# A change to a kernel

A Trainium2 kernel in raw Bass. Each change is traced through the code before it is run; then its result is given, and at the end why.

## The inputs

From the reference program:

~~~python
kernel_name = 'mk_perceiver_d2_seqx_r2_59c0d2'
~~~

The reference program's inputs, by name, type and shape:

~~~text
x: float32 [8, 128, 512]
ctx_1024: float32 [8, 2048, 512]
L0_xattn_key_down: float32 [8, 512, 64]
L0_xattn_query_down: float32 [8, 512, 64]
L0_xattn_query_down_bias: float32 [8, 1, 64]
L0_xattn_value_down: float32 [8, 512, 128]
L0_xattn_value_up: float32 [8, 128, 512]
L0_attn_Wq: float32 [512, 1024]
L0_attn_Wk: float32 [512, 1024]
L0_attn_Wv: float32 [512, 512]
L0_attn_Wo: float32 [512, 512]
L0_attn_lambda_q1: float32 [32]
L0_attn_lambda_k1: float32 [32]
L0_attn_lambda_q2: float32 [32]
L0_attn_lambda_k2: float32 [32]
L0_attn_gamma: float32 [512]
L0_attn_beta: float32 [512]
L0_ffn_Wq: float32 [512, 512]
L0_ffn_Wk: float32 [512, 512]
L0_ffn_Wv: float32 [512, 512]
L0_ffn_Wo: float32 [512, 512]
L0_ffn_g1: float32 [512]
L0_ffn_b1: float32 [512]
L0_ffn_g2: float32 [512]
L0_ffn_b2: float32 [512]
L0_ffn_Wg: float32 [512, 8]
L0_ffn_W1: float32 [8, 512, 256]
L0_ffn_W2: float32 [8, 256, 512]
L1_xattn_Wq: float32 [512, 512]
L1_xattn_bq: float32 [512]
L1_xattn_Wk: float32 [512, 512]
L1_xattn_bk: float32 [512]
L1_xattn_Wv: float32 [512, 512]
L1_xattn_bv: float32 [512]
L1_xattn_Wo: float32 [512, 512]
L1_xattn_bo: float32 [512]
L1_attn_Wq: float32 [512, 512]
L1_attn_Wk: float32 [512, 512]
L1_attn_Wv: float32 [512, 512]
L1_attn_Wo: float32 [512, 512]
L1_attn_bo: float32 [512]
L1_attn_proj: float32 [16, 128, 32]
L1_ffn_Win: float32 [512, 64]
L1_ffn_bin_: float32 [64]
L1_ffn_W1: float32 [64, 16]
L1_ffn_b1: float32 [64, 16]
L1_ffn_W2: float32 [64, 16]
L1_ffn_b2: float32 [64]
L1_ffn_Wout: float32 [64, 512]
L1_ffn_bout: float32 [512]
~~~

## The kernel

This version passes the check below. Parts that the changes do not touch are left out, as marked.

~~~python
import math
from contextlib import ExitStack
import concourse.bass as bass
from concourse import mybir
F32 = mybir.dt.float32
I32 = mybir.dt.int32
U32 = mybir.dt.uint32
ALU = mybir.AluOpType
ACT = mybir.ActivationFunctionType
AX = mybir.AxisListType
P = 128
B = 8
D = 512
DC = D // P
NK = 2048
CH = 512
NCH = NK // CH
# ... lines 18 to 26 left out
    def bank(self, key):
        return self.banks[self.at[key] % len(self.banks)]
    def count(self, turn, key):
        return turn * self.n + self.at[key] + 1
# ... lines 31 to 38 left out
        for key in order:
            done[by(key)] = self.number[key] = done.get(by(key), 0) + 1
    def bank(self, key):
        return self.banks[self.at[key] % len(self.banks)]
    def count(self, key):
        return self.number[key]
# ... lines 45 to 51 left out
class Chain:
    def __init__(self, engine, sem, per_turn=0, turn=0):
        self.engine, self.sem, self.per_turn, self.base, self.n = engine, sem, per_turn, turn * per_turn, 0
# ... lines 55 to 58 left out
    def hold(self):
        self.engine.sem_inc(self.sem, 1)
# ... lines 61 to 66 left out
    def sb(self, name, shape, dtype=F32):
        return self.ctx.enter_context(self.nc.sbuf_tensor(f"{self.phase}_{name}", shape, dtype))
    def ps(self, name, shape, dtype=F32):
        return self.ctx.enter_context(self.nc.psum_tensor(f"{self.phase}_{name}", shape, dtype))
    def sem(self, name):
        return self.ctx.enter_context(self.nc.semaphore(f"{self.phase}_{name}"))
# ... lines 73 to 94 left out
class RowStats:
    def __init__(self, s, name):
        self.stats, self.mv = s.sb(name + "_stats", [P, B, 6]), s.sb(name + "_mv", [P, B, 2])
        self.var, self.half = s.sb(name + "_var", [P, B]), s.sb(name + "_half", [P, B])
# ... lines 99 to 106 left out
    def finish(self, nc, link, batches):
        cols = slice(batches[0], batches[-1] + 1)
        var, half, tmp, y = self.var[:, cols], self.half[:, cols], self.tmp[:, cols], self.rstd[:, cols]
# ... lines 110 to 122 left out
def load(engine, dst, src, sem):
    engine.dma_start(dst, src.rearrange("(c p) n -> p c n", p=P)).then_inc(sem, 16)
# ... lines 125 to 136 left out
def wait_tiles(engine, turn, rings, fill, *reads):
    need = {}
    for key in (fill, *reads):
        ring = next(r for r in rings if key in r.at)
        count = ring.at[key] + 1 + (len(ring.banks) if key is not fill else 0)
        need[ring.out] = (ring.n, max(count, need.get(ring.out, (0, 0))[1]))
    for sem, (per_turn, count) in need.items():
        engine.wait_ge(sem, turn * per_turn + count)
def swishmax_context(nc, x_dram, x_sb, ident, ident_dram, ready, ctx_dram, ctx_t_dram, a, ahead, early):
    H, A, C = 8, 64, 128
# ... lines 147 to 175 stand in the diff
        neg_max, total, factor, scale = (s.sb(n, [P, 2, HG, NCH]) for n in ("neg_max", "total", "factor", "scale"))
        row_min, row_sum = s.sb("row_min", [P, HG]), s.sb("row_sum", [P, HG])
        bank = [s.ps(f"bank{n}", [P, CH]) for n in range(2)]
# ... lines 179 to 190 stand in the diff
        maxed = s.sem("maxed")
        exped = s.sem("exped")
        weighted = s.sem("weighted")
        summed = s.sem("summed")
        spread_out = s.sem("spread_out")
# ... lines 196 to 202 stand in the diff
            return attended[i // 2][:, i % 2]
        def side(which, c, k, m):
            if which in (S1, S2, S4):
# ... lines 206 to 301 stand in the diff
                    a22 = context[:, c, 2:4, 2 * P:]
                    s1, s2, s4 = (sides[:, c, n] for n in range(3))
# ... lines 304 to 327 stand in the diff
                    what, u = t[0], t[1]
                    e = u % 2
                    if what == "exp":
                        c, r = t[2], t[3]
                        n = u * NCH + c
                        act.wait_ge(maxed, n * HG + r + 1)
                        nc.scalar.activation(xes[:, n % XES, r, :], score[r][:], ACT.Exp, bias=neg_max[:, e, r, c:c + 1]).then_inc(exped, 1)
                    elif what == "abs":
# ... lines 336 to 344 stand in the diff
                    elif what == "values":
# ... lines 346 to 356 stand in the diff
                        nc.scalar.copy(weights_t[:, n % 2, B11:B21 + 1], ring.bank(t)[:].rearrange("p (j k q) -> p j k q", k=2, q=P)).then_inc(out_a, 1)
            @block.vector
            def _(dve):
                link = Chain(dve, chain)
                for t in dve_steps:
                    what, u = t[0], t[1]
                    e = u % 2
                    if what == "max":
                        c, r = t[2], t[3]
                        dve.wait_ge(scored, (u * NCH + c) * HG + r + 1)
                        nc.vector.tensor_reduce(neg_max[:, e, r, c:c + 1], score[r][:], AX.X, ALU.max, negate=True).then_inc(maxed, 1)
                    elif what == "weigh":
# ... lines 369 to 371 left out
                        nc.vector.tensor_tensor(xe, xe, score[r][:], ALU.mult).then_inc(weighted, 1)
                    elif what == "combine":
                        dve.wait_ge(maxed, (u + 1) * NCH * HG)
                        link(nc.vector.tensor_reduce(row_min[:], neg_max[:, e], AX.X, ALU.min))
                        nc.vector.tensor_tensor(scale[:, e], row_min[:].unsqueeze(2).broadcast_to([P, HG, NCH]), neg_max[:, e],
                                                ALU.subtract).then_inc(spread_out, 1)
                        dve.wait_ge(summed, (u + 1) * NCH * HG)
# ... lines 379 to 384 left out
                    elif what == "scale":
                        c = t[2]
                        slot = (u * NCH + c) % XES
                        for r in range(HG):
                            nc.vector.tensor_scalar(xes[:, slot, r, :], xes[:, slot, r, :], scale[:, e, r, c:c + 1], None,
                                                    ALU.mult).then_inc(scaled, 1)
# ... lines 391 to 404 stand in the diff
                        else:
                            dve.wait_ge(x_loaded, 16 * (B - 1))
                        rows_of_x.take(nc, link, range(u, B if u else 1), x_sb)
                    elif what == "norm":
                        rows_of_x.apply(nc, hidden[:], u, x_sb).then_inc(normed_x, 1)
                    else:
                        dve.wait_ge(full_d, ring.count(t))
                        if what == "turned":
                            n = u * NCH + t[2]
                            w = weights_t[:, n % 2]
                            b12, b22 = (ring.bank(t)[:, 2 * h * P:2 * (h + 1) * P].rearrange("p (k q) -> p k q", q=P) for h in range(2))
                            link(nc.vector.tensor_copy(w[:, B22], b22))
                            dve.wait_ge(out_a, ring.count(("turned", u, t[2], 0)))
                            nc.vector.tensor_tensor(w[:, T1], b12, w[:, B11], ALU.subtract)
                            link(nc.vector.tensor_tensor(w[:, T3], w[:, B22], b12, ALU.subtract))
                            dve.sem_inc(out_d, 1)
                            link(nc.vector.tensor_tensor(w[:, T2], w[:, B22], w[:, T1], ALU.subtract))
# ... lines 422 to 428 stand in the diff
                            dve.wait_ge(w_loaded["query"], 16 * 2)
                            last = nc.vector.tensor_tensor(queries_t[:, e], ring.bank(t)[:].rearrange("p (m q) -> p m q", q=P),
                                                           q_bias[:].unsqueeze(2).broadcast_to([P, NG, P]), ALU.add)
                        elif what == "output":
                            b = u // NG
                            if u % NG:
                                dve.wait_ge(out_d, ring.count(("output", u - 1)))
                            last = nc.vector.tensor_tensor(x_sb[:, b, :], x_sb[:, b, :], ring.bank(t)[:], ALU.add)
                        last.then_inc(out_d, 1)
            @block.tensor
            def _(pe):
                def evicted(key):
                    pe.wait_ge(ring.out_of(key), ring.count(key))
                for t in pe_steps:
                    what, u = t[0], t[1]
                    b, g = divmod(u, NG)
# ... lines 445 to 458 stand in the diff
                        c = t[2]
                        n = u * NCH + c
                        evicted(("turned", u, c, 0))
                        pe.wait_ge(combined, n + 1)
                        pe.wait_ge(sided, b * NCH + c + 1)
                        if c == 0 and u:
                            pe.wait_ge(values_out_a, u)
                            pe.wait_ge(values_out_d, u)
# ... lines 467 to 472 left out
                        last.then_inc(attended_chunk, 1)
                        continue
                    before = ring.before(t)
# ... lines 476 to 500 stand in the diff
                        pe.wait_ge(ready, 16)
                        for c in range(DC):
                            last = nc.tensor.transpose(bank_t[:, c * P:(c + 1) * P], hidden[:, c * P:(c + 1) * P], ident[:])
                    elif what == "query":
                        evicted(("hidden", u))
                        pe.wait_ge(w_loaded["query"], 16 * 2)
                        for m in range(NG):
                            for c in range(DC):
                                last = nc.tensor.matmul(bank_t[:, m * P:(m + 1) * P], w_query[:, c, m * P:(m + 1) * P], hidden_t[:, c, :],
                                                        start=c == 0, stop=c == DC - 1)
# ... lines 511 to 517 stand in the diff
class Ahead:
    def __init__(self, s, ctx_t_dram, w_dram, dram):
        self.stream = s.sb("stream", [P, NCH, DC, CH])
        self.w = s.sb("w", [P, DC, D])
        self.ctx_t_dram, self.w_dram, self.dram = ctx_t_dram, w_dram, dram
        self.w_loaded = s.sem("w_loaded")
# ... lines 524 to 529 left out
    def load(self, engine, j):
        b, c = AHEAD[j]
        engine.dma_start(self.stream[:, j % 2], self.ctx_t_dram[b * NCH + c]
                         .rearrange("(t p) k -> p t k", p=P)).then_inc(self.landed[j % 2], 16)
    def store(self, engine, j):
        engine.dma_start(self.dram[j], self.staged[:, j % 2].rearrange("p g k d -> p (g k d)")).then_inc(self.stored[j % 2], 16)
def token_attention(nc, phase, x_sb, source, ident, a, twin, finish, ahead, chunks, early):
    H, HD = 16, 32
    STREAMS = 2 if twin else 1
    DQ = STREAMS * D
    QT = DQ // P
    SR = P // HD
    SETS = QT // SR
    NG = H // SR
    SCALE = 1.0 / math.sqrt(HD)
    LAMBDA_INIT = 0.8 - 0.6 * math.exp(-0.3 * (12 - 1))
    with ExitStack() as ctx:
# ... lines 547 to 549 left out
        hidden = s.sb("hidden", [P, 2, D])
        hidden_t = s.sb("hidden_t", [P, 2, DC, P])
        queries_t = s.sb("queries_t", [P, 2, QT, P])
        keys_t = s.sb("keys_t", [P, 2, QT, P])
# ... lines 554 to 563 left out
        total = s.sb("total", [P, 2, SR, SR])
# ... lines 565 to 571 left out
        score = [s.ps(f"score{r}", [P, CH]) for r in range(SR)]
        loaded = s.sem("loaded")
        w_loaded, w_loads = s.sem("w_loaded"), 16 * (3 if twin else 4)
        normed_x = s.sem("normed_x")
        full_a, out_a = s.sem("full_a"), s.sem("out_a")
        full_d, out_d = s.sem("full_d"), s.sem("out_d")
# ... lines 578 to 595 left out
        spare = [("ahead", j, k) for j in chunks for k in range(DC)]
# ... lines 597 to 640 left out
        pe_steps = [x for t in range(B + 2) for x in pe_slot(t)]
        act_steps = [x for t in range(B + 2) for x in act_slot(t)]
        dve_steps = [("norm", 0)] + [x for t in range(B + 2) for x in dve_slot(t)]
        pool_steps = [("norm", 0)] * (not twin) + [x for t in range(B + 2) for x in pool_slot(t)]
        BY_SCALAR = {("query", 0), ("query", 1), ("value", 0), ("turned", 0), ("turned", 2)} | {("ahead", k) for k in range(DC)}
        tiles = [t for t in pe_steps if t[0] != "score"]
# ... lines 647 to 649 left out
        with nc.Block() as block:
            @block.sync
            def _(sp):
# ... lines 653 to 662 left out
                for j in chunks:
                    if j + 2 < len(AHEAD):
                        sp.wait_ge(full_a, ring_a.count(0, ("ahead", j, DC - 1)))
                        ahead.load(sp, j + 2)
                    sp.wait_ge(out_a, ring_a.landed(0, ("ahead", j, DC - 1)))
                    ahead.store(sp, j)
            @block.scalar
            def _(act):
                act.sem_inc(out_a, 2)
# ... lines 672 to 674 left out
                for t in act_steps:
# ... lines 676 to 689 left out
                    act.wait_ge(full_a, ring_a.count(0, t))
# ... lines 691 to 701 left out
                    last.then_inc(out_a, 1)
            @block.vector
            def _(dve):
                dve.sem_inc(out_d, 2)
# ... lines 706 to 724 left out
                for t in dve_steps:
# ... lines 726 to 757 left out
                    dve.wait_ge(full_d, ring_d.count(0, t))
# ... lines 759 to 800 left out
            def _(pe):
                def evicted(key):
                    r = ring_a if key in ring_a.at else ring_d
                    pe.wait_ge(r.out, r.landed(0, key))
                for t in pe_steps:
                    what, b, n = t
                    if what == "score":
# ... lines 808 to 812 left out
                        for i in range(SR):
                            for r in range(SR):
                                rows = slice(r * HD, (r + 1) * HD)
# ... lines 816 to 866 left out
def experts(nc, x_sb, mid, ident, a, ahead, chunks, later):
    E, F = 8, 256
    TURNS = 2
    NB = B // TURNS
    FT = E * F // P
    FE = F // P
    with ExitStack() as ctx:
# ... lines 874 to 881 left out
        inner_t = s.sb("inner_t", [P, FT, NB * P])
# ... lines 883 to 902 left out
        full_a, out_a = s.sem("full_a"), s.sem("out_a")
        full_d, out_d = s.sem("full_d"), s.sem("out_d")
# ... lines 905 to 911 left out
        spare = [("ahead", j, k) for j in chunks for k in range(DC)]
# ... lines 913 to 1051 left out
                            wait_tiles(pe, i, (ring_a, ring_d), t, ("inner", e * FE), ("inner", e * FE + 1))
# ... lines 1053 to 1057 left out
def softmax_context(nc, x_sb, ident, a, ahead, own, later):
    H, HD = 16, 32
    HG = P // HD
    NG = H // HG
    NU = B * NG
    SCALE = 1.0 / math.sqrt(HD)
    KEYS, VALUES, EXPS = 8, 10, 6
    with ExitStack() as ctx:
# ... lines 1066 to 1070 left out
        context_t = ahead.stream
        keys_t = s.sb("keys_t", [P, KEYS, CH])
# ... lines 1073 to 1075 left out
        queries_t = s.sb("queries_t", [P, 2, NG, P])
        heads_t = s.sb("heads_t", [P, 2, NG, P])
        hidden = s.sb("hidden", [P, D])
        hidden_t = s.sb("hidden_t", [P, DC, P])
        rows_of_x = RowStats(s, "x")
        neg_max, total, factor, scale = (s.sb(n, [P, 2, HG, NCH]) for n in ("neg_max", "total", "factor", "scale"))
        row_min, row_sum = s.sb("row_min", [P, HG]), s.sb("row_sum", [P, HG])
        bank = [s.ps(f"bank{n}", [P, CH]) for n in range(3)]
        attended = s.ps("attended", [P, P])
        score = [s.ps(f"score{r}", [P, CH]) for r in range(HG)]
        loaded = s.sem("loaded")
        w_loaded = {"k": own.loaded["k"], "q": own.loaded["q"], "v": ahead.w_loaded, "o": s.sem("loaded_o")}
        normed_x = s.sem("normed_x")
        ctx_t_landed = own.ctx_t_landed
        full_a, out_a = s.sem("full_a"), s.sem("out_a")
        full_d, out_d = s.sem("full_d"), s.sem("out_d")
# ... lines 1092 to 1097 left out
        attended_chunk, heads_out = s.sem("attended_chunk"), s.sem("heads_out")
# ... lines 1099 to 1101 left out
        LAG = NCH + 1
# ... lines 1103 to 1115 left out
        def act_step(n):
            u, c = divmod(n, NCH)
            out = [("exp", u, c, r) for r in range(HG)] * (u < NU)
            out += [("turned", u - 1, c, r) for r in range(HG) if turned_by_scalar(u - 1, c, r)] * (1 <= u <= NU)
            return out + [("value", u + 1, c)] * (u + 1 < NU and (u + 1, c) not in load_no) + [("factor", u)] * (c == NCH - 1 and u < NU)
        def dve_step(n):
            u, c = divmod(n, NCH)
            b, g = divmod(u, NG)
            out = [("max", u, c, r) for r in range(HG)] * (u < NU) + [("key", u + 1, c)] * (u + 1 < NU)
            out += [("turned", u - 1, c, r) for r in range(HG) if not turned_by_scalar(u - 1, c, r)] * (1 <= u <= NU)
            if c < NCH - 1:
                out += [("scale", u - 1, c + 1)] * (1 <= u <= NU)
            else:
                out += [("combine", u), ("scale", u, 0)] * (u < NU)
            out += [("heads", (n - LAG) // NCH)] * (n - LAG >= 0 and (n - LAG) % NCH == NCH - 1)
            out += [("norm", b + 1)] * (g == 1 and c == 0 and b + 1 < B)
            out += [("later", b - 1)] * (g == 1 and c == 2 and b >= 1)
            out += [("hidden", b + 1)] * (g == 2 and c == 1 and b + 1 < B) + [("query", b + 1)] * (g == 2 and c == 2 and b + 1 < B)
            return out + [("output", b - 1)] * (g == 1 and c == 1 and b >= 1)
        STEPS = NU * NCH + LAG
        first_tiles = [(what, 0, c) for c in range(NCH) for what in ("key", "value") if what == "key" or (0, c) not in load_no]
        pe_steps = first_tiles + [("hidden", 0), ("query", 0)] + [t for n in range(STEPS) for t in pe_step(n)] + [("output", B - 1)]
        act_steps = first_tiles + [t for n in range(STEPS) for t in act_step(n)]
        dve_steps = [("norm", 0), ("hidden", 0), ("query", 0)]
        dve_steps += [t for n in range(STEPS) for t in dve_step(n)] + [("output", B - 1)]
        ring = SharedRing(bank, [t for t in pe_steps if t[0] not in ("score", "attend")],
                          {"a": full_a, "d": full_d}, {"a": out_a, "d": out_d},
                          lambda t: "a" if t[0] == "value" or t in first_tiles or t[0] == "turned" and turned_by_scalar(*t[1:]) else "d")
# ... lines 1144 to 1265 left out
                def evicted(key):
                    pe.wait_ge(ring.out_of(key), ring.count(key))
# ... lines 1268 to 1345 left out
def kernel_attention(nc, x_sb, ident, a, own, later):
    H, HD, M = 16, 32, 128
    HG = P // HD
    NG = H // HG
# ... lines 1350 to 1358 left out
        hidden = s.sb("hidden", [P, 2, D])
# ... lines 1360 to 1372 left out
        bank = [s.ps(f"bank{n}", [P, CH]) for n in range(4)]
        score = [s.ps(f"score{r}", [P, CH]) for r in range(HG)]
        bias_loaded, grouped = s.sem("bias_loaded"), s.sem("grouped")
        w_loaded = own.loaded
        ones_set = s.sem("ones_set")
        normed_x = s.sem("normed_x")
        full_a, out_a = s.sem("full_a"), s.sem("out_a")
        full_d, out_d = s.sem("full_d"), s.sem("out_d")
# ... lines 1381 to 1414 left out
        pe_steps = [x for t in range(B + 2) for x in pe_slot(t)]
        act_steps = [x for t in range(B + 2) for x in act_slot(t)]
        dve_steps = [("norm", 0)] + [x for t in range(B + 2) for x in dve_slot(t)]
        BY_SCALAR = {("value", 0), ("features_t", 0), ("features_t", 2), ("hidden", 0), ("num", 0), ("sums", 1)}
        ring = SharedRing(bank, [t for t in pe_steps if t[0] != "score"], {"a": full_a, "d": full_d}, {"a": out_a, "d": out_d},
                          lambda t: "a" if (t[0], t[2]) in BY_SCALAR else "d")
# ... lines 1421 to 1544 left out
                def evicted(key):
                    pe.wait_ge(ring.out_of(key), ring.count(key))
# ... lines 1547 to 1623 left out
class NetWeights:
    M, INNER = 64, 16
# ... lines 1626 to 1635 left out
        self.rows = RowStats(s, "x")
# ... lines 1637 to 1639 left out
    def load(self, sp):
        a, M = self.a, self.M
        sp.wait_ge(self.zeroed, 1)
        for half in range(2):
            rows = slice(half * M, (half + 1) * M)
            units_of = slice(half * self.UNITS, (half + 1) * self.UNITS)
            sp.dma_start(self.w_in[:, :, rows], a["Win"].rearrange("(c p) m -> p c m", p=P)).then_inc(self.loaded, 16)
            sp.dma_start(self.bias_in[rows, :], a["bin"].unsqueeze(1)).then_inc(self.loaded, 16)
            for dst, name in ((self.w1, "W1"), (self.b1, "b1"), (self.w2, "W2")):
                sp.dma_start(dst[rows, :], a[name][:, units_of]).then_inc(self.loaded, 16)
            sp.dma_start(self.w_out[rows, :], a["Wout"]).then_inc(self.loaded, 16)
        sp.dma_start(self.b2[0:M, :], a["b2"].unsqueeze(1)).then_inc(self.loaded, 16)
        sp.dma_start(self.bias_out[:], broadcast(a["bout"])).then_inc(self.loaded, 16)
def scalar_nets(nc, x_sb, out_dram, ident, own):
    TURNS = 2
    NB = B // TURNS
# ... lines 1656 to 1658 left out
        hidden = s.sb("hidden", [P, B, D])
# ... lines 1660 to 1668 left out
        full_a, out_a = s.sem("full_a"), s.sem("out_a")
        full_d, out_d = s.sem("full_d"), s.sem("out_d")
        set_up, relued, summed, stored = s.sem("set_up"), s.sem("relued"), s.sem("summed"), s.sem("stored")
# ... lines 1672 to 1769 left out
        self.stream, self.ctx_t_dram = ahead.stream, ctx_t_dram
        self.dram = {n: a["w" + n] for n in "kq"}
        self.loaded = {n: s.sem("context_loaded_" + n) for n in "kq"}
        self.ctx_t_landed = [s.sem(f"ctx_t_landed{c}") for c in range(NCH)]
    def load_context_t(self, engine, b, c):
        engine.dma_start(self.stream[:, c], self.ctx_t_dram[b * NCH + c]
                         .rearrange("(t p) k -> p t k", p=P)).then_inc(self.ctx_t_landed[c], 16)
# ... lines 1777 to 1782 left out
        self.rows = RowStats(s, "features")
    def load(self, sp, name):
        load(sp, self.w[name], self.a["w" + name], self.loaded[name])
# ... lines 1786 to 1795 left out
        ahead = Ahead(Space(nc, ctx, "ahead"), t["context_t"], t["L1_xattn_Wv"], ahead_dram)
# ... lines 1797 to 1827 left out
    context = a.pop("ctx_1024")
# ... lines 1829 to 1854 left out
~~~

## The check

Each version is built for the chip and then run in the instruction-level simulator with its race detector on. The run must end, and the outputs must be finite and agree with the reference within bounds. A version can fail by a data race, a semaphore race, a deadlock, NaN or inf, wrong values, a read of memory that it has not written, or a refusal by the build. The simulator fills memory that was never written with NaN and refuses most reads of bytes that still belong to an earlier tile. The race detector takes semaphore waits and drains, with what follows from them, as order. Queue order serves between TensorE's matmuls and transposes, except in the row-tile case below; on another engine it does not order a compute instruction's write after an earlier compute instruction's read, whatever the distance. It also counts as data races, when nothing orders them, two engines on one PSUM bank and 32-partition quadrant, reads included; two matmuls from different row tiles of one tiling mode into one bank and quadrant; and two Pool instructions in which different Q7 cores both read or both write the same 16 partitions, the cores being counted from each operand's start partition. A wait on an engine's compute instruction covers its earlier compute instructions. Most reads of SBUF or PSUM bytes last written under another tensor's name are refused, padding included.

## Change 1, to the kernel above

~~~diff
--- before.py
+++ after.py
@@ -147,29 +147,36 @@
     HG = P // A
     NG = H // HG
     NU = B * NG
-    KEYS, XES = 6, 5
+    NQ = NU // 2
+    ODD_KEYS, XES = 5, 5
     A11, A12, A22, S1, S2, S3, S4 = range(7)
     B11, B21, B22, T1, T3, T2, T4 = range(7)
     PRODUCTS = ((A11, B11), (A12, B21), (S4, B22), (S1, T1), (S3, T3), (S2, T2), (A22, T4))
+    P1, P2, P3, P5, P7, P6, P4 = range(7)
+    KEY_TILES = ((P1, P6), (P7, P5), (P2, P3), (P4,))
     with ExitStack() as ctx:
         s = Space(nc, ctx, "swishmax")
         w_key = ahead.w
         w_query = s.sb("w_query", [P, DC, H * A])
         q_bias = s.sb("q_bias", [P, DC])
-        down = s.sb("down", [P, 2, HG, DC, C])
-        up = s.sb("up", [P, 2, HG, D])
+        down = s.sb("down", [P, HG, DC, C])
+        up = s.sb("up", [P, HG, D])
         context = s.sb("context", [P, NCH, DC, D])
         sides = s.sb("sides", [P, NCH, 3, 2, D // 2])
-        context_t = ahead.stream
-        keys_t = s.sb("keys_t", [P, KEYS, CH])
+        context_t = [ahead.stream[:, 2 * n] for n in range(2)]
+        spare = [ahead.stream[:, 2 * n + 1].rearrange("p c k -> p (c k)") for n in range(2)]
+        context_sides = [t[:, 0:3 * D].rearrange("p (s k n) -> p s k n", k=2, n=2 * P) for t in spare]
+        first_sum, u2, u3, u4 = (t[:, 3 * D + 2 * P * n:3 * D + 2 * P * (n + 1)] for t in spare for n in range(2))
+        key_sides = s.sb("key_sides", [P, NG // 2, 3, 2, P])
+        keys_t = s.sb("keys_t", [P, NCH + ODD_KEYS, CH])
         xes = s.sb("xes", [P, XES, HG, CH])
-        unused = s.sb("unused", [P, HG, CH])
+        unused = s.sb("unused", [P, CH])
         weights_t = s.sb("weights_t", [P, 2, 7, 2, P])
         queries_t = s.sb("queries_t", [P, 2, NG, P])
         values_t = s.sb("values_t", [P, DC, HG, P])
-        pair = s.sb("pair", [P, 2, 2, P])
+        first_product = s.sb("first_product", [P, 2, P])
         partial = s.sb("partial", [P, 3, 2, P])
-        inner_t = s.sb("inner_t", [P, 2, HG, P])
+        inner_t = s.sb("inner_t", [P, HG, P])
         hidden = s.sb("hidden", [P, D])
         hidden_t = s.sb("hidden_t", [P, DC, P])
         rows_of_x = RowStats(s, "x")
@@ -179,12 +186,13 @@
         attended = [s.ps(f"attended{n}", [P, 2, 2, P]) for n in range(4)]
         score = [s.ps(f"score{r}", [P, CH]) for r in range(HG)]
         w_loaded = {name: s.sem("loaded_" + name) for name in ("first_key", "key", "query")}
-        slab_landed = [s.sem(f"slab_landed{n}") for n in range(2)]
+        slab_landed = s.sem("slab_landed")
         sided, combined = s.sem("sided"), s.sem("combined")
+        key_sided, ctx_t_sided, first_copied = s.sem("key_sided"), s.sem("ctx_t_sided"), s.sem("first_copied")
         first_x_loaded, x_loaded = s.sem("first_x_loaded"), s.sem("x_loaded")
         normed_x = s.sem("normed_x")
         ctx_landed = [s.sem(f"ctx_landed{c}") for c in range(NCH)]
-        ctx_t_landed = [s.sem(f"ctx_t_landed{c}") for c in range(NCH)]
+        ctx_t_landed = [s.sem(f"ctx_t_landed{n}") for n in range(2)]
         full_a, out_a = s.sem("full_a"), s.sem("out_a")
         full_d, out_d = s.sem("full_d"), s.sem("out_d")
         scored = s.sem("scored")
@@ -196,7 +204,7 @@
         factored = s.sem("factored")
         scaled = s.sem("scaled")
         attended_chunk = s.sem("attended_chunk")
-        values_out_a, values_out_d, values_out_p = s.sem("values_out_a"), s.sem("values_out_d"), s.sem("values_out_p")
+        values_out_a, values_out_d = s.sem("values_out_a"), s.sem("values_out_d")
         chain, chain_pool = s.sem("chain"), s.sem("chain_pool")
         LAG = NCH + 1
         def product(i):
@@ -206,96 +214,139 @@
                 return sides[:, c, (S1, S2, S4).index(which), k, m * P:(m + 1) * P]
             lower, right = which in (A12, A22), which in (A22, S3)
             return context[:, c, 2 * lower + k, 2 * right * P + m * P:2 * right * P + (m + 1) * P]
+        def key_side(which, p, k):
+            if which in (S1, S2, S4):
+                return key_sides[:, p, (S1, S2, S4).index(which), k, :]
+            lower, right = which in (A12, A22), which in (A22, S3)
+            g = 2 * p + (0 if right else 1)
+            return w_key[:, 2 * lower + k, g * P:(g + 1) * P]
+        def context_side(which, n, k):
+            if which in (T1, T2, T4):
+                return context_sides[n][:, (T1, T2, T4).index(which), k, :]
+            lower, right = which in (B21, B22), which in (B22, T3)
+            return context_t[n][:, 2 * lower + k, 2 * right * P:2 * (right + 1) * P]
+        def keys_of(u, c):
+            q = u // 2
+            return keys_t[:, NCH + (q * NCH + c) % ODD_KEYS if u % 2 else c, :]
+        def prod(q, c):
+            return [("prod", q, c, i) for i in range(4)]
+        def key_tiles(n):
+            if n < 1 or (n - 1) // (2 * NCH) + 1 >= NQ:
+                return [], []
+            q, (c, half) = (n - 1) // (2 * NCH) + 1, divmod((n - 1) % (2 * NCH), 2)
+            tiles = prod(q, c)[2 * half:2 * half + 2]
+            return tiles[:1], tiles[1:]
+        def first_keys(n):
+            return {0: (prod(0, 1), prod(0, 2)), 1: (prod(0, 3), [])}.get(n, ([], []))
         def pe_step(n):
             u, c = divmod(n, NCH)
             b, g = divmod(u, NG)
-            out = [("key", 0, c + 1)] * (u == 0 and c + 1 < NCH) + [("score", u, c)] * (u < NU)
-            key, turned = [("key", u + 1, c)] * (u + 1 < NU), [("turned", u - 1, c, r) for r in range(HG)] * (1 <= u <= NU)
+            early_keys, late_keys = first_keys(n)
+            key, key_late = key_tiles(n)
+            turned = [("turned", u - 1, c, r) for r in range(HG)] * (1 <= u <= NU)
+            out = early_keys + [("score", u, c)] * (u < NU) + late_keys
             out += key + turned if n <= LAG else turned[:1] + key + turned[1:]
-            out += [("attend", (n - LAG) // NCH, (n - LAG) % NCH)] * (0 <= n - LAG < NU * NCH)
+            out += [("attend", (n - LAG) // NCH, (n - LAG) % NCH)] * (0 <= n - LAG < NU * NCH) + key_late
             out += [("inner", (n - LAG) // NCH - 1)] * (n - LAG >= NCH and (n - LAG) % NCH == 0)
             out += [("output", (n - LAG) // NCH - 1)] * (n - LAG >= NCH and (n - LAG) % NCH == 1)
             return out + [("hidden", b + 1)] * (g == 2 and c == 1 and b + 1 < B) + [("query", b + 1)] * (g == 2 and c == 2 and b + 1 < B)
+        def firsts(tiles):
+            return [t for t in tiles if t[3] == 0]
         def act_step(n):
             u, c = divmod(n, NCH)
-            out = [("key", 0, c + 1)] * (u == 0 and c + 1 < NCH)
-            key, turned = [("key", u + 1, c)] * (u + 1 < NU), [("turned", u - 1, c, 0)] * (1 <= u <= NU)
+            early_keys, late_keys = first_keys(n)
+            key, key_late = key_tiles(n)
+            turned = [("turned", u - 1, c, 0)] * (1 <= u <= NU)
+            out = firsts(early_keys)
             if n <= LAG:
-                out += [("exp", u, c, r) for r in range(HG)] * (u < NU) + key + turned
+                out += [("exp", u, c, r) for r in range(HG)] * (u < NU) + firsts(late_keys + key) + turned
             else:
-                out += [("exp", u, c, 0)] * (u < NU) + turned + [("exp", u, c, 1)] * (u < NU) + key
+                out += [("exp", u, c, 0)] * (u < NU) + turned + [("exp", u, c, 1)] * (u < NU) + firsts(key)
             out += [("abs", u, c, r) for r in range(HG)] * (u < NU)
             out += [("factor", u)] * (c == NCH - 1 and u < NU)
             return out + [("values", (n - LAG) // NCH, 0)] * (n - LAG >= 0 and (n - LAG) % NCH == NCH - 1)
         def dve_step(n):
             u, c = divmod(n, NCH)
             b, g = divmod(u, NG)
-            out = [("max", u, c, r) for r in range(HG)] * (u < NU) + [("weigh", u, c, r) for r in range(HG)] * (u < NU)
-            out += [("turned", u - 1, c, 1)] * (1 <= u <= NU)
+            early_keys, late_keys = first_keys(n)
+            key, key_late = key_tiles(n)
+            out = early_keys + [("max", u, c, r) for r in range(HG)] * (u < NU) + [("weigh", u, c, r) for r in range(HG)] * (u < NU)
+            out += late_keys + key + [("turned", u - 1, c, 1)] * (1 <= u <= NU)
             if c < NCH - 1:
                 out += [("scale", u - 1, c + 1)] * (1 <= u <= NU)
             else:
                 out += [("combine", u), ("scale", u, 0)] * (u < NU)
-            out += [("inner", (n - LAG) // NCH - 1)] * (n - LAG >= NCH and (n - LAG) % NCH == 0)
+            out += key_late + [("inner", (n - LAG) // NCH - 1)] * (n - LAG >= NCH and (n - LAG) % NCH == 0)
             out += [("output", (n - LAG) // NCH - 1)] * (n - LAG >= NCH and (n - LAG) % NCH == 1)
             out += [("values", (n - LAG) // NCH, 1)] * (n - LAG >= 0 and (n - LAG) % NCH == NCH - 1)
             out += [("stats", 1)] * (n == 1) + [("norm", b + 1)] * (g == 1 and c == 2 and b + 1 < B)
             return out + [("hidden", b + 1)] * (g == 2 and c == 1 and b + 1 < B) + [("query", b + 1)] * (g == 2 and c == 2 and b + 1 < B)
         STEPS = NU * NCH + LAG + 1
-        pe_steps = [("key", 0, 0), ("hidden", 0), ("query", 0)]
+        pe_steps = prod(0, 0) + [("hidden", 0), ("query", 0)]
         pe_steps += [t for n in range(STEPS) for t in pe_step(n)] + [("output", NU - 1)]
-        act_steps = [("key", 0, 0)] + [t for n in range(STEPS) for t in act_step(n)]
-        dve_steps = [("stats", 0), ("norm", 0), ("hidden", 0), ("query", 0)] + [t for n in range(STEPS) for t in dve_step(n)] + [("output", NU - 1)]
+        act_steps = firsts(prod(0, 0)) + [t for n in range(STEPS) for t in act_step(n)]
+        dve_steps = [("key_sides", 0), ("stats", 0), ("norm", 0)] + prod(0, 0) + [("hidden", 0), ("query", 0), ("key_sides", 1)] + [t for n in range(STEPS) for t in dve_step(n)] + [("output", NU - 1)]
         ring = SharedRing(bank, [t for t in pe_steps if t[0] not in ("score", "attend")],
                           {"a": full_a, "d": full_d}, {"a": out_a, "d": out_d},
-                          lambda t: "a" if t[0] == "key" or t[0] == "turned" and t[3] == 0 else "d")
+                          lambda t: "a" if t[0] == "turned" and t[3] == 0 else "d")
         with nc.Block() as block:
             @block.sync
             def _(sp):
-                def load_context_t(b, c):
-                    sp.dma_start(context_t[:, c], ctx_t_dram[b * NCH + c].rearrange("(t p) k -> p t k", p=P)).then_inc(ctx_t_landed[c], 16)
-                load(sp, w_key[:, :, 0:P], a["key_down"][:, 0:P], w_loaded["first_key"])
+                def load_context_t(q, c):
+                    n = q * NCH + c
+                    if n >= 2:
+                        last = ("prod", (n - 2) // NCH, (n - 2) % NCH, 3)
+                        sp.wait_ge(full_d, ring.count(last))
+                    sp.dma_start(context_t[n % 2], ctx_t_dram[q // 2 * NCH + c].rearrange("(t p) k -> p t k", p=P)).then_inc(ctx_t_landed[n % 2], 16)
+                def load_context(b, c):
+                    if b:
+                        sp.wait_ge(attended_chunk, (b * NG - 1) * NCH + c + 1)
+                    sp.dma_start(context[:, c], ctx_dram[b * NCH + c].rearrange("(k p) d -> p k d", p=P)).then_inc(ctx_landed[c], 16)
+                def load_slab(u):
+                    g = u % NG
+                    if u:
+                        sp.wait_ge(full_d, ring.count(("output", u - 1)))
+                    for r in range(HG):
+                        sp.dma_start(down[:, r], a["value_down"][HG * g + r].rearrange("(t p) c -> p t c", p=P)).then_inc(slab_landed, 16)
+                    sp.dma_start(up[:], a["value_up"][HG * g:HG * g + HG].rearrange("h c d -> c h d")).then_inc(slab_landed, 16)
+                load(sp, w_key[:, :, 0:2 * P], a["key_down"][:, 0:2 * P], w_loaded["first_key"])
                 load_context_t(0, 0)
                 sp.dma_start(x_sb[:, 0, :], x_dram[0]).then_inc(first_x_loaded, 16)
                 sp.dma_start(ident[:], ident_dram).then_inc(ready, 16)
+                load_context_t(0, 1)
                 load(sp, w_query[:], a["query_down"], w_loaded["query"])
                 sp.dma_start(q_bias[:], a["query_bias"]).then_inc(w_loaded["query"], 16)
-                load_context_t(0, 1)
-                load(sp, w_key[:, :, P:], a["key_down"][:, P:], w_loaded["key"])
+                load(sp, w_key[:, :, 2 * P:], a["key_down"][:, 2 * P:], w_loaded["key"])
+                load_context_t(0, 2)
                 for b in range(1, B):
                     sp.dma_start(x_sb[:, b, :], x_dram[b]).then_inc(x_loaded, 16)
-                for c in range(2, NCH):
-                    load_context_t(0, c)
-                def load_slab(u):
-                    g = u % NG
-                    for r in range(HG):
-                        sp.dma_start(down[:, u % 2, r], a["value_down"][HG * g + r].rearrange("(t p) c -> p t c", p=P)).then_inc(slab_landed[u % 2], 16)
-                    sp.dma_start(up[:, u % 2], a["value_up"][HG * g:HG * g + HG].rearrange("h c d -> c h d")).then_inc(slab_landed[u % 2], 16)
+                load_context(0, 0)
+                load_context_t(0, 3)
+                load_context(0, 1)
+                load_context_t(1, 0)
+                load_context(0, 2)
+                load_context_t(1, 1)
+                load_context(0, 3)
+                load_slab(0)
                 for n in range(NU * NCH):
-                    u, c = divmod(n, NCH)
-                    b, g = divmod(u, NG)
-                    if g == NG - 2 and b + 1 < B:
-                        sp.wait_ge(full_a, ring.count(("key", u + 1, c)))
-                        load_context_t(b + 1, c)
-                    if c == NCH - 1:
-                        if u >= 2:
-                            sp.wait_ge(full_d, ring.count(("output", u - 2)))
+                    m = n // 2 + 3 + NCH
+                    if n % 2 and m >= NCH + 2 and m < NQ * NCH:
+                        load_context_t(m // NCH, m % NCH)
+                    b, c = divmod(n - 1, NG * NCH)
+                    if n > 1 and 1 <= b and c < NCH:
+                        load_context(b, c)
+                    u, c = divmod(n - 6, NCH)
+                    if u >= 1 and c == 0 and u < NU:
                         load_slab(u)
-                    if u == NU - 2 and c < 2:
-                        sp.wait_ge(full_a, ring.count(("key", NU - 1, c)))
-                        ahead.load(sp, c)
-                sp.wait_ge(full_a, ring.count(("key", NU - 1, NCH - 1)))
+                last = ("prod", NQ - 1, NCH - 1, 3)
+                sp.wait_ge(out_d, ring.count(last))
+                for c in range(2):
+                    ahead.load(sp, c)
                 load(sp, ahead.w[:], ahead.w_dram, ahead.w_loaded)
                 load(sp, early.tile, early.dram, early.loaded)
             @block.gpsimd
             def _(pool):
                 link = Chain(pool, chain_pool)
-                def fetch(b, c):
-                    if b:
-                        pool.wait_ge(attended_chunk, (b * NG - 1) * NCH + c + 1)
-                    else:
-                        pool.wait_ge(ctx_t_landed[NCH - 2], 16)
-                    pool.dma_start(context[:, c], ctx_dram[b * NCH + c].rearrange("(k p) d -> p k d", p=P)).then_inc(ctx_landed[c], 16)
                 def combine_sides(b, c):
                     pool.wait_ge(ctx_landed[c], 16 * (b + 1))
                     a11, a12, a21 = context[:, c, 0:2, 0:2 * P], context[:, c, 2:4, 0:2 * P], context[:, c, 0:2, 2 * P:]
@@ -304,24 +355,32 @@
                     link(nc.gpsimd.tensor_tensor(s1, a21, a22, ALU.add))
                     link(nc.gpsimd.tensor_tensor(s2, s1, a11, ALU.subtract))
                     link(nc.gpsimd.tensor_tensor(s4, a12, s2, ALU.subtract))
-                    nc.gpsimd.tensor_tensor(a21, a11, a21, ALU.subtract).then_inc(sided, 1)
-                def first_value(u):
-                    pool.wait_ge(values_out_a, u + 1)
-                    nc.gpsimd.tensor_tensor(values_t[:, 0:2, 0, :], pair[:, 0], pair[:, 1], ALU.add).then_inc(values_out_p, 1)
-                for b in range(B):
-                    fetch(b, 0)
-                    fetch(b, 1)
-                    combine_sides(b, 0)
-                    fetch(b, 2)
-                    combine_sides(b, 1)
-                    fetch(b, 3)
-                    if b:
-                        first_value(b * NG - 1)
-                    combine_sides(b, 2)
-                    combine_sides(b, 3)
-                    for g in range(NG - 1):
-                        first_value(b * NG + g)
-                first_value(NU - 1)
+                    link(nc.gpsimd.tensor_tensor(a21, a11, a21, ALU.subtract))
+                    pool.sem_inc(sided, 1)
+                def combine_context_t(q, c):
+                    n = q * NCH + c
+                    pool.wait_ge(ctx_t_landed[n % 2], 16 * (n // 2 + 1))
+                    raw = context_t[n % 2]
+                    b11, b12, b21, b22 = raw[:, 0:2, 0:2 * P], raw[:, 0:2, 2 * P:], raw[:, 2:4, 0:2 * P], raw[:, 2:4, 2 * P:]
+                    t1, t2, t4 = (context_sides[n % 2][:, k] for k in range(3))
+                    link(nc.gpsimd.tensor_tensor(t1, b12, b11, ALU.subtract))
+                    link(nc.gpsimd.tensor_tensor(t2, b22, t1, ALU.subtract))
+                    link(nc.gpsimd.tensor_tensor(b12, b22, b12, ALU.subtract))
+                    link(nc.gpsimd.tensor_tensor(t4, t2, b21, ALU.subtract))
+                    pool.sem_inc(ctx_t_sided, 1)
+                for c in range(NCH):
+                    combine_context_t(0, c)
+                    if c:
+                        combine_sides(0, c - 1)
+                combine_context_t(1, 0)
+                combine_sides(0, NCH - 1)
+                for n in range(NU * NCH):
+                    m = n // 2 + 1 + NCH
+                    if n % 2 == 0 and m > NCH and m < NQ * NCH:
+                        combine_context_t(m // NCH, m % NCH)
+                    b, c = divmod(n - 2, NG * NCH)
+                    if n > 2 and 1 <= b and c < NCH:
+                        combine_sides(b, c)
             @block.scalar
             def _(act):
                 for t in act_steps:
@@ -336,9 +395,9 @@
                         c, r = t[2], t[3]
                         n = u * NCH + c
                         act.wait_ge(weighted, n * HG + r + 1)
-                        if n:
-                            act.wait_ge(summed, (n - 1) * HG + r + 1)
-                        nc.scalar.activation(unused[:, r, :], xes[:, n % XES, r, :], ACT.Abs, accum_out=total[:, e, r, c:c + 1]).then_inc(summed, 1)
+                        if n or r:
+                            act.wait_ge(summed, n * HG + r)
+                        nc.scalar.activation(unused[:], xes[:, n % XES, r, :], ACT.Abs, accum_out=total[:, e, r, c:c + 1]).then_inc(summed, 1)
                     elif what == "factor":
                         act.wait_ge(spread_out, u + 1)
                         nc.scalar.activation(factor[:, e], scale[:, e], ACT.Exp).then_inc(factored, 1)
@@ -346,11 +405,13 @@
                         act.wait_ge(attended_chunk, (u + 1) * NCH)
                         if u:
                             act.wait_ge(values_out_d, u)
-                            act.wait_ge(values_out_p, u)
-                        nc.scalar.copy(pair[:], attended[0][:]).then_inc(values_out_a, 1)
-                    elif what == "key":
-                        act.wait_ge(full_a, ring.count(t))
-                        nc.scalar.copy(keys_t[:, (u * NCH + t[2]) % KEYS, :], ring.bank(t)[:]).then_inc(out_a, 1)
+                        nc.scalar.copy(first_product[:], product(P1)).then_inc(values_out_a, 1)
+                    elif what == "prod":
+                        c = t[2]
+                        act.wait_ge(full_d, ring.count(t))
+                        if u or c:
+                            act.wait_ge(out_d, ring.count(("prod", u - (c == 0), (c - 1) % NCH, 2)))
+                        nc.scalar.copy(first_sum, ring.bank(t)[:, 0:2 * P]).then_inc(first_copied, 1)
                     elif what == "turned":
                         n, r = u * NCH + t[2], t[3]
                         act.wait_ge(full_a, ring.count(t))
@@ -391,14 +452,43 @@
                     elif what == "values":
                         dve.wait_ge(attended_chunk, (u + 1) * NCH)
                         dve.wait_ge(values_out_a, u + 1)
-                        p3, p5, p7, p6, p4 = (product(i) for i in range(2, 7))
-                        u2, u3, u4 = (partial[:, i] for i in range(3))
-                        link(nc.vector.tensor_tensor(u2, pair[:, 0], p6, ALU.add))
-                        nc.vector.tensor_tensor(u3, u2, p7, ALU.add)
-                        link(nc.vector.tensor_tensor(u4, u2, p5, ALU.add))
-                        nc.vector.tensor_tensor(values_t[:, 0:2, 1, :], u4, p3, ALU.add)
-                        nc.vector.tensor_tensor(values_t[:, 2:4, 0, :], u3, p4, ALU.subtract)
-                        nc.vector.tensor_tensor(values_t[:, 2:4, 1, :], u3, p5, ALU.add).then_inc(values_out_d, 1)
+                        v2, v3, v4 = (partial[:, i] for i in range(3))
+                        link(nc.vector.tensor_tensor(v2, first_product[:], product(P6), ALU.add))
+                        nc.vector.tensor_tensor(values_t[:, 0:2, 0, :], first_product[:], product(P2), ALU.add)
+                        nc.vector.tensor_tensor(v3, v2, product(P7), ALU.add)
+                        link(nc.vector.tensor_tensor(v4, v2, product(P5), ALU.add))
+                        nc.vector.tensor_tensor(values_t[:, 0:2, 1, :], v4, product(P3), ALU.add)
+                        nc.vector.tensor_tensor(values_t[:, 2:4, 0, :], v3, product(P4), ALU.subtract)
+                        nc.vector.tensor_tensor(values_t[:, 2:4, 1, :], v3, product(P5), ALU.add).then_inc(values_out_d, 1)
+                    elif what == "key_sides":
+                        p = u
+                        dve.wait_ge(w_loaded["key" if p else "first_key"], 16)
+                        a11, a12, a21, a22 = (w_key[:, 2 * k:2 * k + 2, g * P:(g + 1) * P] for g in (2 * p + 1, 2 * p) for k in range(2))
+                        s1, s2, s4 = (key_sides[:, p, n] for n in range(3))
+                        link(nc.vector.tensor_tensor(s1, a21, a22, ALU.add))
+                        link(nc.vector.tensor_tensor(s2, s1, a11, ALU.subtract))
+                        nc.vector.tensor_tensor(s4, a12, s2, ALU.subtract)
+                        nc.vector.tensor_tensor(a21, a11, a21, ALU.subtract).then_inc(key_sided, 1)
+                    elif what == "prod":
+                        c, i = t[2], t[3]
+                        dve.wait_ge(full_d, ring.count(t))
+                        halves_of = [ring.bank(t)[:, 0:2 * P], ring.bank(t)[:, 2 * P:4 * P]]
+                        even, odd = keys_of(2 * u, c), keys_of(2 * u + 1, c)
+                        if i == 0:
+                            dve.wait_ge(first_copied, u * NCH + c + 1)
+                            last = nc.vector.tensor_tensor(u2, first_sum, halves_of[1], ALU.add)
+                        elif i == 1:
+                            dve.wait_ge(out_d, ring.count(("prod", u, c, 0)))
+                            link(nc.vector.tensor_tensor(u3, u2, halves_of[0], ALU.add))
+                            nc.vector.tensor_tensor(u4, u2, halves_of[1], ALU.add)
+                            last = nc.vector.tensor_tensor(even[:, 2 * P:], u3, halves_of[1], ALU.add)
+                        elif i == 2:
+                            dve.wait_ge(out_d, ring.count(("prod", u, c, 1)))
+                            nc.vector.tensor_tensor(odd[:, 0:2 * P], first_sum, halves_of[0], ALU.add)
+                            last = nc.vector.tensor_tensor(odd[:, 2 * P:], u4, halves_of[1], ALU.add)
+                        else:
+                            last = nc.vector.tensor_tensor(even[:, 0:2 * P], u3, halves_of[0], ALU.subtract)
+                        last.then_inc(out_d, 1)
                     elif what == "stats":
                         if u == 0:
                             dve.wait_ge(first_x_loaded, 16)
@@ -422,7 +512,7 @@
                             nc.vector.tensor_tensor(w[:, T4], w[:, T2], w[:, B21], ALU.subtract).then_inc(combined, 1)
                             continue
                         elif what == "inner":
-                            last = nc.vector.tensor_copy(inner_t[:, e], ring.bank(t)[:, 0:HG * P].rearrange("p (h q) -> p h q", q=P))
+                            last = nc.vector.tensor_copy(inner_t[:], ring.bank(t)[:, 0:HG * P].rearrange("p (h q) -> p h q", q=P))
                         elif what == "hidden":
                             last = nc.vector.tensor_copy(hidden_t[:], ring.bank(t)[:].rearrange("p (c q) -> p c q", q=P))
                         elif what == "query":
@@ -445,14 +535,14 @@
                     if what == "score":
                         c = t[2]
                         n = u * NCH + c
-                        evicted(("key", u, c))
+                        evicted(("prod", u // 2, c, 3))
                         if c == 0 and g == 0:
                             evicted(("query", b))
                         for r in range(HG):
                             rows = slice(r * A, (r + 1) * A)
                             if n:
                                 pe.wait_ge(weighted, (n - 1) * HG + r + 1)
-                            nc.tensor.matmul(score[r][:], queries_t[rows, b % 2, g, :], keys_t[rows, n % KEYS, :],
+                            nc.tensor.matmul(score[r][:], queries_t[rows, b % 2, g, :], keys_of(u, c)[rows, :],
                                              start=True, stop=True).then_inc(scored, 1)
                         continue
                     if what == "attend":
@@ -476,25 +566,26 @@
                     if before is not None:
                         evicted(before)
                     bank_t = ring.bank(t)
-                    if what == "key":
-                        c = t[2]
-                        pe.wait_ge(w_loaded["key" if g else "first_key"], 16)
-                        pe.wait_ge(ctx_t_landed[c], 16 * (b + 1))
-                        for k in range(DC):
-                            last = nc.tensor.matmul(bank_t[:], w_key[:, k, g * P:(g + 1) * P], context_t[:, c, k, :],
-                                                    start=k == 0, stop=k == DC - 1)
+                    if what == "prod":
+                        c, n = t[2], u * NCH + t[2]
+                        pe.wait_ge(key_sided, u % 2 + 1)
+                        pe.wait_ge(ctx_t_sided, n + 1)
+                        for i, which in enumerate(KEY_TILES[t[3]]):
+                            left, right = PRODUCTS[which]
+                            for k in range(2):
+                                last = nc.tensor.matmul(bank_t[:, 2 * i * P:2 * (i + 1) * P], key_side(left, u % 2, k), context_side(right, n % 2, k),
+                                                        start=i == 0 and k == 0, stop=which == KEY_TILES[t[3]][-1] and k == 1)
                     elif what == "turned":
                         n, r = u * NCH + t[2], t[3]
                         pe.wait_ge(scaled, n * HG + r + 1)
                         for k in range(DC):
                             last = nc.tensor.transpose(bank_t[:, k * P:(k + 1) * P], xes[:, n % XES, r, k * P:(k + 1) * P], ident[:])
                     elif what == "inner":
-                        pe.wait_ge(values_out_p, u + 1)
                         pe.wait_ge(values_out_d, u + 1)
-                        pe.wait_ge(slab_landed[u % 2], 16 * (HG + 1) * (u // 2 + 1))
+                        pe.wait_ge(slab_landed, 16 * (HG + 1) * (u + 1))
                         for r in range(HG):
                             for m in range(DC):
-                                last = nc.tensor.matmul(bank_t[:, r * P:(r + 1) * P], down[:, u % 2, r, m, :],
+                                last = nc.tensor.matmul(bank_t[:, r * P:(r + 1) * P], down[:, r, m, :],
                                                         values_t[:, m, r, :], start=m == 0, stop=m == DC - 1)
                     elif what == "hidden":
                         pe.wait_ge(normed_x, u + 1)
@@ -511,7 +602,7 @@
                     elif what == "output":
                         evicted(("inner", u))
                         for r in range(HG):
-                            last = nc.tensor.matmul(bank_t[:], inner_t[:, u % 2, r, :], up[:, u % 2, r, :], start=r == 0, stop=r == HG - 1)
+                            last = nc.tensor.matmul(bank_t[:], inner_t[:, r, :], up[:, r, :], start=r == 0, stop=r == HG - 1)
                     last.then_inc(ring.full_of(t), 1)
 AHEAD = [(b, c) for b in range(B) for c in (0, 2)][:14]
 AHEAD_TWIN, AHEAD_PLAIN = 7, 5
~~~

### Trace

1. Hunks in order.
- Buffers: `down`, `up`, `unused`, `inner_t` and `pair` shrink; `key_sides` is new; `keys_t` goes from 6 to 9 slots. `context_t` becomes stream slots 0 and 2, and slots 1 and 3 hold `context_sides`, `first_sum`, `u2`, `u3`, `u4`.
- Semaphores: one `slab_landed`; new `key_sided`, `ctx_t_sided`, `first_copied`; `ctx_t_landed` is now two, by parity; `values_out_p` goes.
- Schedule: "key" tiles become four "prod" tiles per (q, c), all counted on `full_d`/`out_d`.
- SP: the load order and loop are rewritten, and context loads move here from Pool.
- Pool: `combine_context_t` is added, `first_value` goes.
- ACT: copies the first half of each prod 0; `unused` is shared by both r.
- DVE: key sides, prod evictions, and all the value sums.
- PE: prod matmuls from sides; single slabs.

2. Space. Saved: `down` 4096, `up` 4096, `unused` 2048, `pair` 1024, `inner_t` 1024, which is 12288 bytes per partition. Added: `keys_t` 3 × 2048 = 6144 and `key_sides` 1536 × 4 = 6144, again 12288. The net is zero. A spare slot is 2048 elements, and 3·512 + 2·256 = 2048 fits exactly.

3. Algebra. Is the Winograd product right for keys? `for g in (2 * p + 1, 2 * p) for k in range(2)` gives a11, a12 from the odd group and a21, a22 from the even one. S3 overwrites a21, and `key_side` fetches S3 with lower false and right true, the same place. T3 likewise sits in b12. Odd keys are P1+P2 and u4+P3; even keys are u3−P4 and u3+P5. This agrees with the value sums.

4. Prod matmuls put two products into one bank with `start=i == 0 and k == 0`. The Trainium skill's PSUM page says a first-flag matmul clears the bits of the whole bank in the quadrants written, so the second product, in other columns, overwrites and then accumulates. That closes.

5. Ring order. DVE must evict d tiles in PE order. After n = LAG, PE gives prod, turned 1, late prod, inner, output, hidden, query; DVE gives the same. At n = 0 both have prod(0,1), then prod(0,2). At n = 1 both have prod(0,3), then prod(1,0,0) and (1,0,1). The counts agree.

6. Scratch hazards. Can ACT overwrite `first_sum` too soon? It waits `out_d` for the previous tile 2, the last reader. DVE tile 0 waits `first_copied`, which also keeps ACT and DVE apart in that bank. `u2` is read in tile 1, and tile 2 waits tile 1's `out_d` before the next tile 0. `u3` is last read in tile 3; the next write follows a wait on the next tile 0, which covers it.

7. Key slots. prod(q+1, c) runs at steps 8q+1+2c and 8q+2+2c. The even slot c was read by score at step 8q+c. For c ≥ 1 the odd slot replaced belongs to (q, c−1), scored at 8q+3+c; for c = 1 that is step 8q+4, the same step as the write. DVE handles "max" first, with `dve.wait_ge(scored, ...)`, so the read is complete.

8. Which context chunks reach the two slots? With linear index q·4+c, SP preloads (0,0), (0,1), (0,2), (0,3), (1,0), (1,1), that is 0 to 5. The loop then has `m = n // 2 + 3 + NCH` under `if n % 2 and m >= NCH + 2`. n = 0 is even and skipped. n = 1: m = 0+3+4 = 7. n = 3: m = 8. n = 5: m = 9. Does any other line load index 6? The only other calls are the six preloads. Index 6, (1,2), is never loaded.

9. Pool's sequence for comparison: 0 to 3, then `combine_context_t(1, 0)` is 4, then `m = n // 2 + 1 + NCH` gives 5 at n = 0, 6 at n = 2, and 63 at n = 116. Pool does expect 6.

10. Following it. Even parity receives 0, 2 and 4, so `ctx_t_landed[0]` stands at 48. For index 6 Pool runs `pool.wait_ge(ctx_t_landed[n % 2], 16 * (n // 2 + 1))`, which is 64. SP at n = 1 loads 7 after waiting for prod(1,1,3), index 5; Pool combined 5 earlier, so this passes. At n = 3 SP wants index 8, the next even increment, but first waits `full_d` for `last`, which is prod(1,2,3).

11. That tile is PE's: `pe.wait_ge(ctx_t_sided, n + 1)` needs 7 at index 6. Pool has posted 6 (indices 0 to 5) and is held before the seventh. So Pool waits for SP's load 8, SP waits for PE's prod(1,2,3), and PE waits for Pool. No other instruction raises `ctx_t_landed[0]`. PE meets this at step 5, since `key_tiles(5)` gives q = 1, c = 2, half = 0.

12. Does anything stop the run before that? Preloads: index 2 waits prod(0,0,3), which needs only the first key columns, chunk 0 and their sides. Index 3 waits prod(0,1,3), with chunk 1 already queued. Index 4 waits prod(0,2,3), behind score(0,0), whose query inputs were issued earlier. Index 5 waits prod(0,3,3). ACT at n = 0 does prod(0,1,0), the exps, prod(0,2,0), the abs; DVE does prod(0,1), max, weigh, prod(0,2). No cycle arises there.

13. Remaining places. Slots are reloaded only after PE's last read, and Pool's side writes follow the landing, so they are ordered too. `key_sided` is 1, then 2, before use. Pool's chained in-place writes each follow a `link`, whose body is left out. The single slab waits output u−1. The abs writes to `unused` wait for the preceding `summed`.

14. Weighing. No race, wrong operand or space refusal was found on the way to step 5. The three-way wait among Pool, SP and PE depends only on fixed counts, so it holds on every schedule. The forecast is a deadlock, with the simulator stopping while Pool waits for 64 on `ctx_t_landed[0]`.

Verdict before the run: it deadlocks (chance of passing: 3 in 100).

### Result

The version deadlocked.

~~~text
DeadlockException: Deadlock detected!
simulate(): machine quiescent with 25 timeline(s) still parked — deadlock:
  Core 0: PE waits for PL, PL waits for SP, SP waits for PE.
  Core 0: PE is stuck at I-8252 (Matmult, kernel.py:576): swishmax_ctx_t_sided (Sem124) is 6 and must be >= 7. PL I-488 (EventSemaphore, just before kernel.py:366) would add 1, but comes 4 instructions after I-480, where PL is stuck; 57 more instructions would add to it.
  Core 0: PL is stuck at I-480 (TensorTensor, kernel.py:366): swishmax_ctx_t_landed0 (Sem133) i
~~~

## Trying a fix

Steps 8 to 11 found it: "swishmax_ctx_t_sided (Sem124) is 6 and must be >= 7" at PE is step 11's count. Pool's line is cut after Sem133, `ctx_t_landed[0]`. The `+ 3` in SP's `m` skips index 6; `+ 2` supplies it and keeps loads 7 to 63.

~~~diff
--- before.py
+++ after.py
@@ -330,5 +330,5 @@
                 load_slab(0)
                 for n in range(NU * NCH):
-                    m = n // 2 + 3 + NCH
+                    m = n // 2 + 2 + NCH
                     if n % 2 and m >= NCH + 2 and m < NQ * NCH:
                         load_context_t(m // NCH, m % NCH)
~~~

SP now loads 6 at n = 1 and 63 at n = 115, each index once, so Pool's counts on both parities are met. Load m waits for PE step 2m - 10, while its first prod runs at step 2m - 7. The context and slab loads between them wait for no later step than their users. The risk is a race or wrong value after step 5 that the deadlock hid; space is unchanged, and the recounted operands agree, so a pass is likely. Chance of passing: 85 in 100.

The patched version deadlocked.

~~~text
DeadlockException: Deadlock detected!
simulate(): machine quiescent with 38 timeline(s) still parked — deadlock:
  Core 0: PE is stuck at I-16580 (Matmult, kernel.py:588): swishmax_slab_landed (Sem120) is 1488 and must be >= 1536. Everything found on this core that adds to it has run; SP I-373 (DMACopy, k
~~~

### A second try, on top of the first

The first fault is gone: PE now sits at `kernel.py:588`, which waits for 1536 on `slab_landed` and finds 1488; SP's part is cut. Each `load_slab` raises it by 16 × (HG + 1) = 48, so 1488 is 31 slabs and 1536 is `inner` of u = 31. SP's loop gives slab u at n = 4u + 6 through `divmod(n - 6, NCH)`. Slab 30 comes at n = 126, slab 31 would need n = 130, but `range(NU * NCH)` ends at 127. The change's offset of 6 set this off. A repair must issue slab 31 after `output` of 30. Widening the range would also call `load_context(8, 0)`, past the last batch, so the call goes after the loop. Context loads end at n = 116, key chunks at n = 115, and Pool's two series at n = 117 and 116, so none is cut.

~~~diff
--- before.py
+++ after.py
@@ -339,4 +339,5 @@
                     if u >= 1 and c == 0 and u < NU:
                         load_slab(u)
+                load_slab(NU - 1)
                 last = ("prod", NQ - 1, NCH - 1, 3)
                 sp.wait_ge(out_d, ring.count(last))
~~~

`load_slab(31)` waits for `output` of 30, at step 130, and `inner` of 31 comes at step 133, so the count reaches 1536 without a cycle. That wait also follows PE's last reads of `down` and `up`. The loads for the next phase now start later, yet nothing in this phase needs them. What remains is a race or wrong value that only a completed run shows; the detector reported none in the run so far, which favours a pass. Chance of passing: 88 in 100.

The patched version passed the check.

The run confirms both patches together: no deadlock, no race, values within bounds; the first patch alone ran into the second fault, the second was not run alone, and the patched version was not run on a chip. It cures both faults with loads that were missing. The next phase's loads now queue behind `output` of 30. They could instead go before `load_slab(NU - 1)`, untried.

## Why change 1 failed

A wait that no reachable increment meets never ends, and fixed preloads plus a loop must cover each index the consumer counts. This comes from the code and the runs. Before the change, the branch `g == NG - 2` loaded all four chunks of the next batch.

The second fault breaks the same rule at the loop's end: a load moved to a later trip still needs that trip to exist. Before, `c == NCH - 1` put each slab inside the range.

The Trainium skill's page "Debugging Trainium Hangs" names unsatisfiable waits as a cause of hangs, so a chip would hang too.

The trace in hindsight. The forecast was right. Steps 8 to 11 decided it, and the first message bears out step 12's finding that no earlier cycle stops the run.

Step 11, "No other instruction raises `ctx_t_landed[0]`", is false as worded: besides load 8, SP's even loads 10 to 62 raise it too, though all come behind load 8 on SP's queue.

Step 12, "needs only the first key columns, chunk 0 and their sides", is false: DVE's evictions come after ("stats", 0), which waits for `first_x_loaded`, and tile 0 also needs ACT's `first_copied`.

Step 13 checked the slab's wait but missed that slab 31 is never loaded, as the second run showed; the patched version loads it after the loop. The bank reuse behind the correction to step 12 (`ring.before`) and step 13's `link` rest on left-out bodies.

To carry over. When a change rewrites a producer loop with preloads and shifted indices, list the first indices after the preloads and the last trip of every load in it, and match both against the consumer's list.
